# A change to a kernel

A Trainium2 kernel in raw Bass. Each change is traced through the code before it is run; then its result is given, and at the end why.

## The kernel

This version passes the check below. Parts that the changes do not touch are left out, as marked.

~~~python
import math
from contextlib import ExitStack
import concourse.bass as bass
from concourse import mybir
ALU = mybir.AluOpType
ACT = mybir.ActivationFunctionType
AX = mybir.AxisListType
F32 = mybir.dt.float32
F32R = mybir.dt.float32r
BF16 = mybir.dt.bfloat16
F16 = mybir.dt.float16
P = 128
B, SEQ, C = 8, 512, 256
CK = C // P
QT = SEQ // P
# ... lines 16 to 36 left out
def reach(eng, sem, value):
    if not isinstance(value, int) or value > 0:
        eng.wait_ge(sem, value)
# ... lines 40 to 52 left out
class AttentionWeights:
    def __init__(self, nc, ctx, w_q, w_kv, w_dense):
# ... lines 55 to 63 left out
        self.hi = ctx.enter_context(nc.semaphore("aw_hi"))
# ... lines 65 to 85 left out
    def parts(self, n, dst=None, stage=None):
        _, name, k, col, width = self.pieces[n]
# ... lines 88 to 92 left out
    def split_hi(self, act, n, dst=None, stage=None):
        raw, hi, _ = self.parts(n, dst, stage)
        self.wait_loaded(act, n)
        act.activation(hi, raw, ACT.Copy).then_inc(self.hi, 1)
    def split_lo(self, dve, n):
        raw, hi, lo = self.parts(n)
        dve.wait_ge(self.hi, n + 1)
        dve.tensor_tensor(lo, raw, as_f32(hi), ALU.subtract).then_inc(self.lo, 1)
    def split_lo_pool(self, pool, n, dst=None, stage=None):
        raw, hi, lo = self.parts(n, dst, stage)
        pool.wait_ge(self.hi, n + 1)
        pool.tensor_tensor(lo, raw, as_f32(hi), ALU.subtract).then_inc(self.lo_pool, 1)
class Constants:
    def __init__(self, nc, ctx, m):
        def sb(n, shape):
            return ctx.enter_context(nc.sbuf_tensor(n, shape, F32))
        def sem(n):
            return ctx.enter_context(nc.semaphore(n))
        self.m = m
        self.sim = sb("sim", [P, CK, E])
        self.sq = sb("sim_sq", [P, CK, E])
        self.norm = sb("sim_norm", [P, E])
        self.rnorm = sb("sim_rnorm", [P, E])
        self.simn = sb("sim_unit", [P, CK, E])
        self.gate = sb("gate_rows", [P, E])
        self.loaded, self.filled, self.squared = sem("const_loaded"), sem("const_filled"), sem("sim_squared")
        self.summed, self.copied, self.clamped = sem("sim_summed"), sem("sim_copied"), sem("sim_clamped")
        self.powered, self.unit = sem("sim_powered"), sem("sim_unit_ready")
        self.hi, self.lo = sem("sim_hi_ready"), sem("sim_lo_ready")
        self.gexp, self.gsum = sem("gate_exp_ready"), sem("gate_sum_ready")
    def load(self, sp, sim_matrix, gates):
        sp.dma_start(self.sim[:], sim_matrix.rearrange("(k p) e -> p k e", p=P)).then_inc(self.loaded, 16)
        sp.dma_start(self.gate[:], gates.partition_broadcast(P)).then_inc(self.loaded, 16)
    def fill(self, pool, ones):
        m, filled = self.m, self.filled
        pool.memset(ones, 1.0).then_inc(filled, 1)
        pool.memset(m.power[:], -0.5).then_inc(filled, 1)
        pool.memset(m.ident[:], 0.0).then_inc(filled, 1)
        pool.memset(m.causal[:], 0.0).then_inc(filled, 1)
        pool.iota(m.rank_i[:], pattern=[[-1, E]], base=E, channel_multiplier=0).then_inc(filled, 1)
        pool.wait_ge(filled, 5)
        pool.affine_select(out=m.ident[:], in_=m.ident[:], compare_op=ALU.not_equal, fill=1.0, base=0,
                           pattern=[[-1, P]], channel_multiplier=1).then_inc(filled, 1)
        pool.affine_select(out=m.causal[:, SEQ - P:], in_=m.causal[:, SEQ - P:], compare_op=ALU.is_ge, fill=MASKED, base=0,
                           pattern=[[-1, P]], channel_multiplier=1).then_inc(filled, 1)
        pool.tensor_scalar(m.rank[:], m.rank_i[:], 1.0 / 64, None, ALU.mult).then_inc(filled, 1)
        pool.wait_ge(filled, 8)
    def inverse_norm(self, pool):
        pool.wait_ge(self.copied, 1)
        pool.tensor_scalar(self.norm[:], self.norm[:], NORM_MIN ** 2, None, ALU.max).then_inc(self.clamped, 1)
        pool.wait_ge(self.clamped, 1)
        pool.tensor_tensor(self.rnorm[:], self.norm[:], self.m.power[:, 0:E], ALU.pow).then_inc(self.powered, 1)
    def sums(self, pe, sums, ones):
        pe.wait_ge(self.filled, 1)
        pe.wait_ge(self.squared, 1)
        for k in range(CK):
            last = pe.matmul(sums, ones, self.sq[:, k], start=(k == 0), stop=(k == CK - 1))
        last.then_inc(self.summed, 1)
    def squares(self, dve):
        dve.wait_ge(self.loaded, 32)
        dve.tensor_tensor(self.sq[:], self.sim[:], self.sim[:], ALU.mult).then_inc(self.squared, 1)
    def sigmoids(self, dve):
        dve.wait_ge(self.gexp, 1)
        dve.tensor_scalar(self.gate[:], self.gate[:], 1.0, None, ALU.add).then_inc(self.gsum, 1)
        dve.wait_ge(self.gsum, 1)
        dve.reciprocal(self.m.sig[:], self.gate[:]).then_inc(self.gsum, 1)
    def copy_sums(self, dve, sums):
        dve.wait_ge(self.summed, 1)
        dve.tensor_copy(self.norm[:], sums).then_inc(self.copied, 1)
    def units(self, dve):
        dve.wait_ge(self.powered, 1)
        for k in range(CK):
            last = dve.tensor_tensor(self.simn[:, k], self.sim[:, k], self.rnorm[:], ALU.mult)
        last.then_inc(self.unit, 1)
    def split_lo(self, dve):
        dve.wait_ge(self.unit, 1)
        dve.wait_ge(self.hi, CK)
        for k in range(CK):
            last = dve.tensor_tensor(self.m.simw[:, k, E:2 * E], self.simn[:, k], as_f32(self.m.simw[:, k, 0:E]),
                                     ALU.subtract)
        last.then_inc(self.lo, 1)
    def gate_exps(self, act):
        act.wait_ge(self.loaded, 32)
        act.activation(self.gate[:], self.gate[:], ACT.Exp, scale=-1.0).then_inc(self.gexp, 1)
    def split_hi(self, act):
        act.wait_ge(self.unit, 1)
        for k in range(CK):
            act.activation(self.m.simw[:, k, 0:E], self.simn[:, k], ACT.Copy).then_inc(self.hi, 1)
def ffn_slots(eng, slot):
    for T in range(TILES + 2):
# ... lines 183 to 193 left out
def ffn(nc, m, name, aw, sim_matrix, gates, q_proj, k_proj, v_proj, o_proj, x_in, out):
    with ExitStack() as ctx:
        def sb(n, shape, dt=F32):
            return ctx.enter_context(nc.sbuf_tensor(f"{name}_{n}", shape, dt))
        def ps(n):
            return ctx.enter_context(nc.psum_tensor(f"{name}_{n}", [P, 512], F32))
        def sem(n):
            return ctx.enter_context(nc.semaphore(f"{name}_{n}"))
        def mix_half(e, half):
            if e == 0 and half == 0:
                return wm[:, 0:CK * WIDE].rearrange("p (k n) -> p k n", k=CK)[:, :, 0:QKV]
            at = CK * WIDE + (2 * e + half - 1) * CK * QKV
# ... lines 206 to 252 left out
        p_sum = sb("prob_sum", [P, 1])
        p_rsum = sb("prob_rsum", [P, 1])
# ... lines 255 to 264 left out
        const = Constants(nc, ctx, m) if aw else None
        if aw:
            aw.place(nc, at, stage_out)
        if const:
            x_first, x_rest = [sem(f"x_first{i}") for i in range(3)], sem("x_rest")
        mix_loaded, out_loaded = m.mix_loaded, m.out_loaded
        w_hi, w_lo, w_lo_pool = m.w_hi, m.w_lo, m.w_lo_pool
        nth = 0 if const else 1
        stats_done, mv_done, var_done, rstd_done = sem("stats"), sem("mv"), sem("var_eps"), sem("rstd")
        y_done, ss_done, ss_min_done, rn_done = sem("y"), sem("y_ss"), sem("y_ss_min"), sem("y_rn")
        yT_tr, yT_hi, yT_lo = sem("yT_tr"), sem("yT_hi"), sem("yT_lo")
        sim_in, head_ready, dot_read, logit_done, top_done = sem("sim_in"), sem("head_rdy"), sem("dot_read"), sem("logit"), sem("top")
        pool_gate, key_top_done, g_exp_done = sem("pool_gate"), sem("key_top"), sem("g_exp")
        kept_done, rsum_done, w_done, w_out_done = sem("kept"), sem("g_rsum"), sem("w"), sem("w_out")
        mix_ready, mix_done, out_ready, out_done = sem("mix_rdy"), sem("mix_done"), sem("out_rdy"), sem("out_done")
        merged, v_hi, v_lo = sem("merged"), sem("v_hi"), sem("v_lo")
        qk_tr, qk_hi, qk_lo = sem("qk_tr"), sem("qk_hi"), sem("qk_lo")
        scores_ready, sbias_done, exp_done = sem("scores_rdy"), sem("sbias"), sem("exp")
        p_rsum_done = sem("p_rsum")
        pt_tr, pt_hi, pt_lo, av_ready = sem("pt_tr"), sem("pt_hi"), sem("pt_lo"), sem("av_rdy")
        av_half_done, av_done, av_hi, av_lo = sem("av_half"), sem("av"), sem("av_hi"), sem("av_lo")
        x_merged = sem("x_merged")
        if out is not None:
            stored = sem("stored")
# ... lines 289 to 322 left out
        def _(sp):
            def load_x(sp, sem, t0, t1):
                sp.dma_start(m.x[:, t0:t1, :], x_rows[:, t0:t1, :]).then_inc(sem, 16)
# ... lines 326 to 342 left out
            if const:
                x_rows = x_in.rearrange("b (t p) c -> p (b t) c", p=P)
                load_x(sp, x_first[0], 0, 1)
                const.load(sp, sim_matrix, gates)
            load_mix(0)
            if const:
# ... lines 349 to 351 left out
            if const:
# ... lines 353 to 357 left out
            if const:
# ... lines 359 to 362 left out
            if aw:
                for n in range(EARLY):
# ... lines 365 to 371 left out
                    src, _, _, _, width = aw.pieces[n]
# ... lines 373 to 382 left out
        def _(pe):
            def bank_free(T, i):
                p = i - RING if i != RING or not inside(T, 0) else -RING
                if not inside(T, 2):
                    reach(pe, mix_done, E * T + p + 1)
# ... lines 388 to 398 left out
            def transpose_y(T, t):
                pe.wait_ge(y_done, T + 1)
                reach(pe, qk_lo, T - 2)
# ... lines 402 to 406 left out
            def mix_first(T, t):
# ... lines 408 to 412 left out
                reach(pe, mix_done, E * (T - 1) + 1)
                n = 0
                for k in range(CK):
                    for h, wh in ((0, 0), (0, 1), (1, 0)):
                        moving = mix_half(0, 1)[:, k] if wh else gate_columns(slice(0, WIDE))[:, k]
# ... lines 418 to 448 left out
            def transpose_probs(T, t):
                pe.wait_ge(exp_done, T + 1)
                reach(pe, av_done, T)
                for j in range(t + 1):
                    last = pe.transpose(pt[:, j * P:(j + 1) * P], prob[:, j * P:(j + 1) * P], m.ident[:])
                last.then_inc(pt_tr, 1)
            def attend(T, t):
                pe.wait_ge(pt_hi, T + 1)
                pe.wait_ge(pt_lo, T + 1)
                pe.wait_ge(v_lo, T + 1)
                for j in range(t + 1):
                    for half in range(2):
                        last = pe.matmul(pt[:, 0:2 * P], v[:, j, half], pT[:, j].rearrange("p h q -> p (h q)"),
                                         start=(j == 0 and half == 0), stop=(j == t and half == 1))
                last.then_inc(av_ready, 1)
            def project(T, t, g, bank):
                if g == 0:
                    pe.wait_ge(av_lo, T + 1)
                if isinstance(T, int) and T == 0:
                    split_done(pe, E + g)
                bank_free(T + 2, g if not inside(T + 2, 0) else 3 * g + 2)
                for i, (h, wh) in enumerate(((0, 0), (1, 0), (0, 1))):
                    last = pe.matmul(bank[:], avT[:, t % 2, h], wo[:, g, wh], start=(i == 0), stop=(i == 2))
                last.then_inc(out_ready, 1)
            def slot(T, t):
                for e in range(E):
                    if inside(T, 0) and e > 0:
                        mix(T, t, e)
                    if e % 2 and inside(T, 2):
                        project(T - 2, (t + 2) % QT, e // 2, ring[out_bank(T, e // 2)])
                    if e == 0 and inside(T, -1):
                        transpose_y(T + 1, (t + 1) % QT)
                    if e == 2 and inside(T, -1):
                        mix_first(T + 1, (t + 1) % QT)
                    if e == 4 and inside(T, 1):
                        transpose_qk(T - 1, (t + 3) % QT)
                    if e == 6 and inside(T, 1):
                        scores(T - 1, (t + 3) % QT)
                    if e == 9 and inside(T, 1):
                        transpose_probs(T - 1, (t + 3) % QT)
                    if e == 12 and inside(T, 1):
                        attend(T - 1, (t + 3) % QT)
            if const:
                const.sums(pe, sc[:, 0:E], odd[:, 0, 0:P])
                pe.wait_ge(const.filled, 8)
            transpose_y(0, 0)
            mix_first(0, 0)
            ffn_slots(pe, slot)
        @block.vector
        def _(dve):
            def ln_stats(T, t):
                if const and isinstance(T, int) and T < QT:
                    dve.wait_ge(x_first[min(T, 2)], 16)
                elif const:
                    dve.wait_ge(x_rest, 16 * (B - 1))
                if T >= TILES:
                    dve.wait_ge(x_merged, T - TILES + 1)
                dve.bn_stats(stats[:, t % 2], tile_of(m.x, T % TILES)).then_inc(stats_done, 1)
            def ln_aggregate(T, t):
                dve.wait_ge(stats_done, T + 1)
                reach(dve, var_done, T - 1)
                settle(dve)
                dve.bn_aggr(mv[:, t % 2], stats[:, t % 2]).then_inc(mv_done, 1)
            def ln_apply(T, t):
                dve.wait_ge(rstd_done, T + 1)
                if T < TILES:
                    reach(dve, yT_tr, T - 1)
                    reach(dve, ss_done, T - 1)
                into = y[:, t % 2] if T < TILES else aw.z0[:, T - TILES]
                dve.tensor_scalar(into, tile_of(m.x, T % TILES), mv[:, t % 2, 0:1], rstd[:, t % 2:t % 2 + 1],
                                  ALU.subtract, ALU.mult).then_inc(y_done, 1)
            def split_y(T, t):
                dve.wait_ge(yT_hi, T + 1)
                dve.tensor_tensor(yT[:, t % 2, 1], tr[:, 0:C], as_f32(yT[:, t % 2, 0]), ALU.subtract).then_inc(yT_lo, 1)
            def gate_dot(T, t):
                dve.wait_ge(head_ready, T + 1)
                dve.tensor_copy(dot[:], head[:, QKV + E:WIDE]).then_inc(logit_done, 1)
                dve.wait_ge(logit_done, 3 * T + 1)
                dve.tensor_tensor(dot[:], head[:, QKV:QKV + E], dot[:], ALU.add).then_inc(dot_read, 1)
            def gate_logit(T, t):
                dve.wait_ge(dot_read, T + 1)
                dve.wait_ge(rn_done, T + 1)
                reach(dve, pool_gate, 9 * T)
                dve.scalar_tensor_tensor(logit[:], dot[:], y_rn[:, t % 2:t % 2 + 1], m.sig[:],
                                         ALU.mult, ALU.subtract).then_inc(logit_done, 1)
            def gate_top(T, t):
                dve.wait_ge(logit_done, 3 * T + 2)
                settle(dve)
# ... lines 537 to 541 left out
            def gate_kept(T, t):
                dve.wait_ge(pool_gate, 9 * T + 9)
                dve.wait_ge(g_exp_done, T + 1)
                dve.tensor_tensor(g_kept[:], g_exp[:], chosen[:], ALU.mult).then_inc(kept_done, 1)
# ... lines 546 to 548 left out
            def gate_rsum(T, t):
                dve.wait_ge(logit_done, 3 * T + 3)
                dve.reciprocal(g_rsum[:], g_sum[:]).then_inc(rsum_done, 1)
            def gate_weights(T, t):
                dve.wait_ge(rsum_done, T + 1)
                dve.tensor_scalar(w[:, t], g_kept[:], g_rsum[:, 0:1], None, ALU.mult).then_inc(w_done, 1)
            def sum_mix(T, t, e):
# ... lines 556 to 559 left out
                if e < 2:
                    reach(dve, merged, 2 * T - 2)
# ... lines 562 to 567 left out
                if e < 2:
                    dve.tensor_scalar(into, bank[:, 0:QKV], w[:, t, e:e + 1], None, ALU.mult).then_inc(mix_done, 1)
                else:
                    dve.scalar_tensor_tensor(into, bank[:, 0:QKV], w[:, t, e:e + 1], into,
                                             ALU.mult, ALU.add).then_inc(mix_done, 1)
            def sum_output(T, t, g, bank):
# ... lines 574 to 581 left out
                dve.scalar_tensor_tensor(x, bank[:, 0:C], wt[:, 2 * g:2 * g + 1], x, ALU.mult, ALU.add)
                if g == 0:
                    dve.tensor_scalar(odd[:, t % 2], bank[:, C:2 * C], wt[:, 1:2], None, ALU.mult).then_inc(out_done, 1)
                else:
                    dve.scalar_tensor_tensor(odd[:, t % 2], bank[:, C:2 * C], wt[:, 2 * g + 1:2 * g + 2], odd[:, t % 2],
                                             ALU.mult, ALU.add).then_inc(out_done, 1)
# ... lines 588 to 591 left out
            def score_max(T, t):
                n = (t + 1) * P
                dve.wait_ge(scores_ready, T + 1)
                reach(dve, pt_tr, T)
# ... lines 596 to 603 left out
            def prob_rsum(T, t):
                dve.wait_ge(exp_done, T + 1)
                dve.reciprocal(p_rsum[:], p_sum[:]).then_inc(p_rsum_done, 1)
            def output_weights(T, t):
                dve.wait_ge(p_rsum_done, T + 1)
                dve.tensor_scalar(w_out[:, t % 2], w[:, t], p_rsum[:, 0:1], 0.5, ALU.mult, ALU.mult).then_inc(w_out_done, 1)
            def sum_av(T, t):
                dve.wait_ge(av_ready, T + 1)
                dve.tensor_copy(av_half[:], pt[:, P:2 * P]).then_inc(av_half_done, 1)
                reach(dve, av_lo, T)
# ... lines 614 to 621 left out
            def slot(T, t):
                nxt, prev, nn = (t + 1) % QT, (t + 3) % QT, (t + 2) % QT
                for e in range(E):
# ... lines 625 to 657 left out
                    if inside(T, 1):
                        if e == 4:
                            split_qk(T - 1, prev)
                        if e == 7:
                            score_max(T - 1, prev)
                        if e == 9:
                            prob_rsum(T - 1, prev)
                        if e == 10:
                            split_probs(T - 1, prev)
                        if e == 11:
                            output_weights(T - 1, prev)
                        if e == 13:
                            sum_av(T - 1, prev)
                    if aw and T == TILES and e in EARLY_LO:
                        aw.split_lo(dve, EARLY - 2 + EARLY_LO.index(e))
            if const:
                const.squares(dve)
            ln_stats(0, 0)
            ln_aggregate(0, 0)
            if const:
                const.copy_sums(dve, sc[:, 0:E])
                const.sigmoids(dve)
            ln_apply(0, 0)
            if const:
                const.units(dve)
            split_y(0, 0)
            if const:
                const.split_lo(dve)
# ... lines 686 to 701 left out
        def _(act):
            def y_squares(T, t):
                act.wait_ge(y_done, T + 1)
                reach(act, ss_min_done, T - 1)
                reach(act, ss_done, T)
# ... lines 707 to 714 left out
            def gate_exp(T, t):
                act.wait_ge(pool_gate, 9 * T + 3)
                reach(act, kept_done, T)
                act.activation(g_exp[:], gated[:], ACT.Exp, bias=neg_max[:, 0:1]).then_inc(g_exp_done, 1)
            def exponentials(T, t):
                n = (t + 1) * P
                act.wait_ge(sbias_done, T + 1)
                reach(act, p_rsum_done, T)
                act.activation(prob[:, 0:n], prob[:, 0:n], ACT.Exp, bias=s_bias[:, 0:1], scale=-1.0,
                               accum_out=p_sum[:, 0:1]).then_inc(exp_done, 1)
# ... lines 725 to 755 left out
            if const:
                const.gate_exps(act)
            y_squares(0, 0)
            split_y(0, 0)
            if const:
                const.split_hi(act)
                act.wait_ge(const.lo, 1)
            act.activation(gate_columns(slice(QKV, WIDE)), as_f32(m.simw[:]), ACT.Copy).then_inc(sim_in, 1)
# ... lines 764 to 770 left out
        def _(pool):
            def ln_rstd(T, t):
                pool.wait_ge(mv_done, T + 1)
                reach(pool, rstd_done, T)
# ... lines 775 to 777 left out
                reach(pool, y_done, T - 1)
                pool.tensor_tensor(rstd[:, t % 2:t % 2 + 1], var_eps[:], m.power[:, 0:1], ALU.pow).then_inc(rstd_done, 1)
            def y_rnorm(T, t):
                pool.wait_ge(ss_done, T + 1)
                reach(pool, rn_done, T)
# ... lines 783 to 785 left out
                reach(pool, logit_done, 3 * (T - 2) + 2)
                pool.tensor_tensor(y_rn[:, t % 2:t % 2 + 1], y_ss_min[:], m.power[:, 0:1], ALU.pow).then_inc(rn_done, 1)
            def gate_choice(T, t):
                n = 9 * T
                pool.wait_ge(top_done, T + 1)
                reach(pool, g_exp_done, T)
                reach(pool, kept_done, T)
                settle(pool)
                pool.tensor_scalar(idle[:], top[:, 0:1], 0.0, None, ALU.is_le).then_inc(pool_gate, 1)
                pool.tensor_scalar(neg_max[:], top[:, 0:1], 0.0, -1.0, ALU.max, ALU.mult).then_inc(pool_gate, 1)
# ... lines 796 to 799 left out
                pool.tensor_tensor(at_rank[:], at_second[:], m.rank[:], ALU.mult).then_inc(pool_gate, 1)
# ... lines 801 to 803 left out
            def gate_chosen(T, t):
# ... lines 805 to 808 left out
                pool.tensor_scalar(fallback[:], key[:], key_top[:, 1:2], idle[:, 0:1], ALU.is_ge, ALU.mult).then_inc(pool_gate, 1)
                pool.wait_ge(pool_gate, n + 8)
                pool.tensor_tensor(chosen[:], fallback[:], active[:], ALU.add).then_inc(pool_gate, 1)
            def merge_qkv(T, t):
                a = acc[:, t % 2]
                pool.wait_ge(mix_done, E * T + E)
                reach(pool, qk_tr, T)
                pool.tensor_tensor(qkv[:, 0:2 * H], a[:, 0, 0:2 * H], a[:, 1, 0:2 * H], ALU.add).then_inc(merged, 1)
                reach(pool, v_lo, T)
# ... lines 818 to 838 left out
            def slot(T, t):
                nxt, prev, nn = (t + 1) % QT, (t + 3) % QT, (t + 2) % QT
# ... lines 841 to 844 left out
                if inside(T, 1):
                    merge_qkv(T - 1, prev)
                    split_v(T - 1, prev)
# ... lines 848 to 860 left out
                if inside(T, 1):
                    split_av(T - 1, prev)
# ... lines 863 to 867 left out
            if const:
                const.fill(pool, odd[:, 0, 0:P])
            ln_rstd(0, 0)
            if const:
                const.inverse_norm(pool)
# ... lines 873 to 881 left out
LAST_LAG = 4
PROB_SCALE = 2.0 ** 15
# ... lines 884 to 898 left out
def use_index(b, h, place):
    n = [i for i, (uh, up, _) in enumerate(USES) if (uh, up) == (h, place)][0]
    return len(PROLOGUE) + ITEM_USES * b + n
def use_of(b, what):
    if what in NEXT_ITEM:
        return len(PROLOGUE) + ITEM_USES * (b - 1) + [w for _, _, w in USES].index(what) if not (
            isinstance(b, int) and b == 0) else PROLOGUE.index(what)
    return len(PROLOGUE) + ITEM_USES * b + [w for _, _, w in USES].index(what)
def attention_slots(slot):
    def run(eng):
        for b in range(B):
            for h in range(HEADS):
                slot(b, h)
        for h in range(LAST_LAG):
            slot(B, h)
    return run
def turn_of(i):
    return QT - 1 - i
def unit(b, h, lag):
    item, head = (b, h - lag) if h >= lag else (b - 1, h - lag + HEADS)
    number = item * HEADS + head
    if isinstance(b, int) and not 0 <= number < B * HEADS:
        return None
    return item, head, number
def attention(nc, m, aw):
    with ExitStack() as ctx:
        def sb(n, shape, dt=F32):
            return ctx.enter_context(nc.sbuf_tensor(f"attn_{n}", shape, dt))
        def ps(n):
            return ctx.enter_context(nc.psum_tensor(f"attn_{n}", [P, 512], F32))
        def sem(n):
            return ctx.enter_context(nc.semaphore(f"attn_{n}"))
        kT_at = nc.sbuf_base
        kT = nc.alloc_sbuf_tensor_at("attn_kT", [P, GROUPS, HL, SEQ], F32R, offset=kT_at)
        sb("early_space", [P, aw.words()])
        wk, wv, wq = aw.early["wk"], aw.early["wv"], aw.early["wq"]
        wd = sb("wd", [P, HL, 1, HEADS * C], F32R)
        stats = sb("ln_stats", [P, QT, 6])
        mv = sb("ln_mean_var", [P, QT, 2])
        var_eps = sb("ln_var_eps", [P, QT])
        rstd = sb("ln_rstd", [P, QT])
        z = nc.alloc_sbuf_tensor_at("attn_z", [P, QT, C], F32, offset=kT_at)
        zT = sb("zT", [P, HL, CK, SEQ], F32R)
        v = sb("v", [P, QT, HL, K_COLS], F32R)
# ... lines 943 to 949 stand in the diff
        turned_long = sb("turned_long", [P, 2, HL * 7 * P], F16)
        turned_short = sb("turned_short", [P, 3, HL * 3 * P], F16)
        stage = nc.alloc_sbuf_tensor_at("attn_dense_stage", [P, LATE - 1, Q_COLS], F32, offset=nc.sbuf_base)
        pT_long = sb("probsT_long", [P, HL, LONG_COLS], F32R)
        pT_short = sb("probsT_short", [P, HL, SHORT_COLS], F32R)
        cT = sb("ctxT", [P, HL, SEQ], F32R)
        pj = [ps(f"projections{i}") for i in range(2)]
        sc = [ps(f"scores{i}") for i in range(QT - 1)]
# ... lines 958 to 963 stand in the diff
        p_hi, p_lo = sem("prob_hi"), sem("prob_lo")
        t_landed = [sem(f"turned{i}") for i in range(QT // 2)]
        long_cast, short_cast = sem("long_probsT"), sem("short_probsT")
        c_ready, c_hi, c_lo = sem("c_ready"), sem("c_hi"), sem("c_lo")
        d_ready, x_added = sem("d_ready"), sem("x_added")
        block = ctx.enter_context(nc.Block())
        def use_halves(n, what):
            bank = pj[n % 2]
            if what[0] == "z":
                at = slice(what[1] * 2 * P, (what[1] + 1) * 2 * P)
                return bank[:].rearrange("p (k n) -> p k n", k=CK), zT[:, 0, :, at], zT[:, 1, :, at]
            if what[0] == "q":
                return bank[:], qT[:, what[1] % 2, 0], qT[:, what[1] % 2, 1]
            if what[0] == "k":
                return bank[:], kT[:, what[1], 0], kT[:, what[1], 1]
            pair, j = what[1:]
            at = slice(pair * 2 * D, (pair + 1) * 2 * D)
            return bank[:, 0:2 * D], v[:, j, 0, at], v[:, j, 1, at]
        def prob_halves(i):
            at = HL * PROB_AT[i]
            return prob[:, at:at + HL * (i + 1) * P]
        def prob_half(half, i):
            return prob_halves(i).rearrange("p (j h k) -> p j h k", h=HL, k=P)[:, :, half]
        def pair_of(i):
            return i // 2
        def pair_columns(pair):
            at, to = HL * PROB_AT[2 * pair], HL * (PROB_AT[2 * pair + 1] + (2 * pair + 2) * P)
            return prob[:, at:to]
        def turned(n, pair):
            return turned_long[:, n % 2] if pair else turned_short[:, n % 3]
        def landed(n, i):
            at = HL * (PROB_AT[i] - PROB_AT[i // 2 * 2])
            return turned(n, pair_of(i))[:, at:at + HL * (i + 1) * P]
        def cast(n, i):
            blocks = (pT_long if pair_of(i) else pT_short)[:].rearrange("p h (b q) -> p b h q", q=P)
            first = n % 2 + (0 if i % 2 else 2)
            return blocks[:, first:first + 4 * i + 1:4]
        def in_tail(n):
            return n >= B * HEADS - LAST_LAG
        def ctx_bank(n):
            return pj[0] if in_tail(n) and n % 2 else cx
        def ctx_half(n, half):
            return zT[:, half, 0] if in_tail(n) and n % 2 else cT[:, half]
        def scores_bank(i):
            return sc[turn_of(i) % (QT - 1)]
        def done_of(n, i):
            return QT * n + turn_of(i) + 1
# ... lines 1011 to 1013 left out
        def _(sp):
# ... lines 1015 to 1019 left out
            for n in range(B * HEADS):
                for pair in (1, 0):
                    sp.wait_ge(p_lo, done_of(n, 2 * pair))
                    if pair:
                        reach(sp, long_cast, 2 * (n - 1))
                    else:
                        reach(sp, short_cast, 2 * (n - 2))
# ... lines 1027 to 1029 left out
        def _(pe):
# ... lines 1031 to 1035 left out
            def project(b, n, what):
                reach(pe, pj_lo, n - 1)
                bank = pj[n % 2]
                if what[0] == "z":
                    for t in (2 * what[1], 2 * what[1] + 1):
                        reach(pe, z_done, (b - 1) * QT + t + 1)
# ... lines 1042 to 1056 left out
            def scores(u, i):
# ... lines 1058 to 1061 left out
                reach(pe, s_max, done_of(n, QT - 1) if i == 0 else done_of(n - 1, 0 if i == QT - 1 else i))
# ... lines 1063 to 1072 left out
            def attend(u):
                b, h, n = u
                long = h % 2 == 0
                pe.wait_ge(long_cast if long else short_cast, 2 * (n // 2 * 2 + 2))
# ... lines 1077 to 1080 left out
                reach(pe, c_lo, n - 1 if in_tail(n) else n)
# ... lines 1082 to 1084 left out
                buffer, blocks = (pT_long, QT) if long else (pT_short, 2)
# ... lines 1086 to 1090 left out
            def dense(u, member):
                b, h, n = u
                half, first = 1 - h % 2, h // 2 * 2
# ... lines 1094 to 1097 left out
                if first == 0 and member == 0:
                    reach(pe, x_added, 2 * b - half)
                for t in range(2):
                    at = (member + (0 if t else 2)) * P
                    row = (first + member) * C
                    mm = product(dn[half][:, t * C:(t + 1) * C], lambda a: ctx_half(n, a)[:, at:at + P],
# ... lines 1104 to 1107 left out
            def slot(b, h):
                now, last = unit(b, h, 0), unit(b, h, LAST_LAG)
# ... lines 1110 to 1115 left out
                if now:
                    scores(now, 3)
                    scores(now, 2)
                place("B")
                if now:
                    scores(now, 1)
                    scores(now, 0)
                place("C")
                done = last if b < B else unit(b, h, LAST_LAG + 1) if h else None
# ... lines 1125 to 1132 left out
                    dense(last, 0)
                    dense(last, 1)
            for n, what in enumerate(PROLOGUE):
                project(0, n, what)
            attention_slots(slot)(pe)
        @block.vector
        def _(dve):
            def layer_norm(b, t):
                T = (b - 1) * QT + t
                dve.bn_stats(stats[:, t], tile_of(m.x, b * QT + t)).then_inc(stats_done, 1)
                dve.wait_ge(stats_done, T + 1)
                reach(dve, var_done, T - QT + 1)
                settle(dve)
                dve.bn_aggr(mv[:, t], stats[:, t]).then_inc(mv_done, 1)
            def layer_norm_apply(b, t):
                T = (b - 1) * QT + t
                dve.wait_ge(rstd_done, T + 1)
                if b > 1:
                    dve.wait_ge(pj_ready, use_of(b - 1, ("z", t // 2)) + 1)
                dve.tensor_scalar(z[:, t], tile_of(m.x, b * QT + t), mv[:, t, 0:1], rstd[:, t:t + 1],
                                  ALU.subtract, ALU.mult).then_inc(z_done, 1)
            def split(n, what):
                raw, hi, lo = use_halves(n, what)
                dve.wait_ge(pj_hi, n + 1)
                if what[0] == "q":
                    dve.scalar_tensor_tensor(lo, raw, SCALE, as_f32(hi), ALU.mult, ALU.subtract).then_inc(pj_lo, 1)
                else:
                    dve.tensor_tensor(lo, raw, as_f32(hi), ALU.subtract).then_inc(pj_lo, 1)
            def score_max(u, i):
                _, h, n = u
                dve.wait_ge(s_ready, QT * n + turn_of(i) + 1)
                reach(dve, p_lo, done_of(n - 1, i))
                at, width = PROB_AT[i], (i + 1) * P
                raw = scores_bank(i)[:, 0:width]
                row = m.causal[:, SEQ - width:]
                if i == 0:
                    dve.tensor_tensor(expo[:, 0:P], scores_bank(0)[:, P:2 * P], row, ALU.add).then_inc(s_summed, 1)
                    dve.wait_ge(s_summed, n + 1)
                    row = expo[:, 0:P]
                settle(dve)
# ... lines 1173 to 1186 stand in the diff
                at, width = PROB_AT[i], (i + 1) * P
                dve.scalar_tensor_tensor(prob_half(1, i), expo[:, at:at + width].rearrange("p (j k) -> p j k", k=P),
                                         p_factor[:, h % 2, i:i + 1], prob_half(0, i),
                                         ALU.mult, ALU.subtract).then_inc(p_lo, 1)
            def split_context(u):
                _, h, n = u
                dve.wait_ge(c_hi, n + 1)
                dve.scalar_tensor_tensor(ctx_half(n, 1), ctx_bank(n)[:], 1.0 / PROB_SCALE, as_f32(ctx_half(n, 0)),
                                         ALU.mult, ALU.subtract).then_inc(c_lo, 1)
            def add_to_x(b, half):
                dve.wait_ge(d_ready, 2 * b + 2 - half)
                x = m.x[:, b * QT + 2 * half:b * QT + 2 * half + 2, :].rearrange("p t c -> p (t c)")
                dve.tensor_tensor(x, x, dn[half][:], ALU.add).then_inc(x_added, 1)
            def slot(b, h):
                now, prev, last = unit(b, h, 0), unit(b, h, 1), unit(b, h, LAST_LAG)
                def place(p):
                    what = projections(h).get(p)
# ... lines 1204 to 1210 stand in the diff
                    score_max(now, 3)
                if last:
                    split_context(last)
                if now:
                    score_max(now, 2)
# ... lines 1216 to 1223 stand in the diff
                if not (isinstance(b, int) and b >= B - 1):
                    if 8 <= h < 12:
                        layer_norm(b + 1, h - 8)
                    if 9 <= h < 13:
                        layer_norm_apply(b + 1, h - 9)
                place("F")
                if h == LAST_LAG - 2 and last and b < B or h == LAST_LAG - 1 and b == B:
                    add_to_x(b - 1, 1)
                if h == LAST_LAG - 1 and last:
                    add_to_x(b - 1, 0)
            for n, what in enumerate(PROLOGUE):
                split(n, what)
            attention_slots(slot)(dve)
        @block.scalar
        def _(act):
            def split(n, what):
                raw, hi, _ = use_halves(n, what)
                act.wait_ge(pj_ready, n + 1)
                act.activation(hi, raw, ACT.Copy, scale=SCALE if what[0] == "q" else 1.0).then_inc(pj_hi, 1)
            def exponential(u, i):
                _, h, n = u
                act.wait_ge(s_max, done_of(n, i))
                at, width = PROB_AT[i], (i + 1) * P
                act.activation(expo[:, at:at + width], expo[:, at:at + width], ACT.Exp, bias=s_bias[:, h % 2, i:i + 1],
# ... lines 1248 to 1254 stand in the diff
                               scale=p_factor[:, h % 2, i:i + 1]).then_inc(p_hi, 1)
            def split_context(u):
                _, h, n = u
                act.wait_ge(c_ready, n + 1)
                act.activation(ctx_half(n, 0), ctx_bank(n)[:], ACT.Copy, scale=1.0 / PROB_SCALE).then_inc(c_hi, 1)
            def slot(b, h):
                now, prev, last = unit(b, h, 0), unit(b, h, 1), unit(b, h, LAST_LAG)
                def place(p):
                    what = projections(h).get(p)
                    if what and has_projection(b, h, what):
                        split(use_index(b, h, p), what)
                if prev:
                    for i in reversed(range(QT)):
                        split_probs(prev, i)
                if last:
                    split_context(last)
                if now:
                    exponential(now, 3)
                    exponential(now, 2)
                place("B")
                if now:
                    exponential(now, 1)
                place("C")
                if now:
                    exponential(now, 0)
                place("D")
                place("E")
                place("F")
                if b == 0 and h < 2:
                    for n in (EARLY + 2 * h, EARLY + 2 * h + 1):
                        aw.split_hi(act, n, wd, stage)
            for n, what in enumerate(PROLOGUE):
                split(n, what)
# ... lines 1288 to 1293 stand in the diff
                reach(pool, rstd_done, T - QT + 1)
                settle(pool)
                pool.tensor_scalar(var_eps[:, t:t + 1], mv[:, t, 1:2], LN_EPS, None, ALU.add).then_inc(var_done, 1)
                pool.wait_ge(var_done, T + 1)
                reach(pool, z_done, T - QT + 1)
                pool.tensor_tensor(rstd[:, t:t + 1], var_eps[:, t:t + 1], m.power[:, 0:1], ALU.pow).then_inc(rstd_done, 1)
            def cast_turned(u, i):
                b, h, n = u
                pool.wait_ge(t_landed[pair_of(i)], 16 * (n + 1))
                reach(pool, c_ready, n // 2 * 2 - 1 if pair_of(i) else n // 2 * 2)
                pool.tensor_copy(cast(n, i), landed(n, i).rearrange("p (j h q) -> p j h q", h=HL, q=P)).then_inc(
                    long_cast if pair_of(i) else short_cast, 1)
            def slot(b, h):
                if b == 0 and h < 2:
                    for n in (EARLY + 2 * h, EARLY + 2 * h + 1):
                        aw.split_lo_pool(pool, n, wd, stage)
                if b == 0 and h == 1:
                    pool.wait_ge(aw.lo_pool, EARLY - 2 + LATE)
                long, short = unit(b, h, 2), unit(b, h, 3)
                if long and long[2] + 1 < B * HEADS:
                    pool.wait_ge(p_lo, done_of(long[2] + 1, 0))
                if short and h % 2 == 0:
                    cast_turned(short, 1)
                    cast_turned(short, 0)
                if long:
                    cast_turned(long, 3)
                    cast_turned(long, 2)
                if short and h % 2:
                    cast_turned(short, 1)
# ... lines 1323 to 1328 stand in the diff
    with ExitStack() as ctx:
        def sb(n, shape, dt=F32):
            return ctx.enter_context(nc.sbuf_tensor(n, shape, dt))
        m = Resident()
        m.x = sb("x", [P, TILES, C])
        m.ident = sb("ident", [P, P])
        m.causal = sb("causal_row", [P, SEQ], BF16)
        m.power = sb("power", [P, E])
        m.rank_i = sb("rank_i", [P, E], mybir.dt.int32)
        m.rank = sb("rank", [P, E])
        m.sig = sb("sigmoid_gates", [P, E])
        m.simw = sb("sim_weights", [P, CK, 2 * E], F32R)
        m.mix_loaded = [ctx.enter_context(nc.semaphore(f"mix_loaded{i}")) for i in range(MIX_IN_FLIGHT)]
        m.out_loaded = [ctx.enter_context(nc.semaphore(f"out_loaded{i}")) for i in range(OUT_IN_FLIGHT)]
        m.w_hi, m.w_lo, m.w_lo_pool = [ctx.enter_context(nc.semaphore(n)) for n in ("w_hi", "w_lo", "w_lo_pool")]
        m.aw = AttentionWeights(nc, ctx, w_q, w_kv, w_dense)
        ffn(nc, m, "ffn1", m.aw, sim_matrix, gates, q_proj, k_proj, v_proj, o_proj, x_in, None)
        attention(nc, m, m.aw)
        ffn(nc, m, "ffn2", None, None, None, q_proj, k_proj, v_proj, o_proj, None, out)
_INS = ["L0_attn_x", "L0_attn_w_q", "L0_attn_w_kv", "L0_attn_w_dense", "L0_ffn_sim_matrix", "L0_ffn_gates",
        "L0_ffn_q_proj", "L0_ffn_k_proj", "L0_ffn_v_proj", "L0_ffn_o_proj"]
def kernel(**inputs):
    import numpy as _np
    import concourse.bacc as _bacc
    from concourse import mybir as _mybir
    from concourse.bass_utils import run_bass_kernel_spmd as _run
    nc = _bacc.Bacc("TRN2", target_bir_lowering=False, num_devices=1)
    arrays, args = {}, []
    for name in _INS:
        a = _np.ascontiguousarray(inputs[name])
        arrays[f"in_{name}_dram"] = a
        args.append(nc.dram_tensor(f"in_{name}_dram", a.shape, _mybir.dt.from_np(a.dtype), kind="ExternalInput").ap())
    out = nc.dram_tensor("out_0_dram", (B, SEQ, C), F32, kind="ExternalOutput").ap()
    program(nc, args, out)
    r = _run(nc, [arrays], core_ids=[0])
    return r.results[0]["out_0_dram"]
~~~

## The check

Each version is built for the chip and then run in the instruction-level simulator with its race detector on. The run must end, and the outputs must be finite and agree with the reference within bounds. A version can fail by a data race, a semaphore race, a deadlock, NaN or inf, wrong values, a read of memory that it has not written, or a refusal by the build. The simulator fills memory that was never written with NaN and refuses most reads of bytes that still belong to an earlier tile.

## Change 1, to the kernel above

~~~diff
--- before.py
+++ after.py
@@ -943,7 +943,7 @@
         qT = sb("qT", [P, 2, HL, SEQ], F32R)
         s_bias = sb("score_neg_max", [P, 2, QT])
         p_sum = sb("prob_sum", [P, 2, QT])
-        p_rsum = sb("prob_rsum", [P, 2, QT])
+        scale_rows = sb("prob_scale", [P, 2])
         expo = sb("exponentials", [P, PROB_COLS])
         p_factor = sb("prob_factor", [P, 2, QT])
         prob = sb("probs", [P, HL * PROB_COLS], F16)
@@ -958,6 +958,7 @@
         cx = ps("ctx")
         dn = [ps("dense0"), ps("dense1")]
         stats_done, mv_done, var_done, rstd_done, z_done = sem("stats"), sem("mv"), sem("var_eps"), sem("rstd"), sem("z")
+        scaled, r_scaled = sem("prob_scale_set"), sem("prob_sum_scaled")
         pj_ready, pj_hi, pj_lo = sem("pj_ready"), sem("pj_hi"), sem("pj_lo")
         s_summed = sem("s_summed")
         s_ready, s_max, e_done, r_done = sem("s_ready"), sem("s_max"), sem("exp"), sem("rsum")
@@ -1173,14 +1174,6 @@
                 dve.tensor_tensor_reduce(expo[:, at:at + width], raw, row,
                                          -1.0, BIGGEST, ALU.add, ALU.min,
                                          s_bias[:, h % 2, i:i + 1]).then_inc(s_max, 1)
-            def prob_rsum(u, i):
-                _, h, n = u
-                dve.wait_ge(e_done, done_of(n, i))
-                half = slice(i, i + 2)
-                dve.reciprocal(p_rsum[:, h % 2, half], p_sum[:, h % 2, half]).then_inc(r_done, 1)
-                dve.wait_ge(r_done, 4 * n + 3 - i)
-                dve.tensor_scalar(p_factor[:, h % 2, half], p_rsum[:, h % 2, half], PROB_SCALE, None,
-                                  ALU.mult).then_inc(r_done, 1)
             def split_probs(u, i):
                 _, h, n = u
                 dve.wait_ge(p_hi, done_of(n, i))
@@ -1204,7 +1197,6 @@
                     if what and has_projection(b, h, what):
                         split(use_index(b, h, p), what)
                 if prev:
-                    prob_rsum(prev, 0)
                     for i in reversed(range(QT)):
                         split_probs(prev, i)
                 if now:
@@ -1216,8 +1208,6 @@
                     score_max(now, 1)
                     score_max(now, 0)
                 place("B")
-                if now:
-                    prob_rsum(now, 2)
                 place("C")
                 place("D")
                 place("E")
@@ -1248,7 +1238,7 @@
                                scale=-1.0, accum_out=p_sum[:, h % 2, i:i + 1]).then_inc(e_done, 1)
             def split_probs(u, i):
                 _, h, n = u
-                act.wait_ge(r_done, 4 * n + 4 - i // 2 * 2)
+                act.wait_ge(r_done, 2 * n + 2 - i // 2)
                 reach(act, t_landed[pair_of(i)], 16 * n)
                 at, width = PROB_AT[i], (i + 1) * P
                 act.activation(prob_half(0, i), expo[:, at:at + width].rearrange("p (j k) -> p j k", k=P), ACT.Copy,
@@ -1288,6 +1278,13 @@
             attention_slots(slot)(act)
         @block.gpsimd
         def _(pool):
+            def prob_factor(u, i):
+                _, h, n = u
+                half = slice(i, i + 2)
+                pool.wait_ge(e_done, done_of(n, i))
+                reach(pool, p_lo, done_of(n - 2, i))
+                pool.tensor_tensor(p_factor[:, h % 2, half], scale_rows[:], p_sum[:, h % 2, half],
+                                   ALU.divide).then_inc(r_done, 1)
             def ln_rstd(b, t):
                 T = (b - 1) * QT + t
                 pool.wait_ge(mv_done, T + 1)
@@ -1323,6 +1320,12 @@
                     cast_turned(short, 0)
                 if 8 <= h < 12 and not (isinstance(b, int) and b >= B - 1):
                     ln_rstd(b + 1, h - 8)
+                now = unit(b, h, 0)
+                if now:
+                    prob_factor(now, 2)
+                    prob_factor(now, 0)
+            pool.memset(scale_rows[:], PROB_SCALE).then_inc(scaled, 1)
+            pool.wait_ge(scaled, 1)
             attention_slots(slot)(pool)
 def program(nc, inputs, out):
     x_in, w_q, w_kv, w_dense, sim_matrix, gates, q_proj, k_proj, v_proj, o_proj = inputs
~~~

### Trace

1. The hunks, in order.
- `p_rsum` [P,2,QT] (32 bytes a partition) goes; `scale_rows` [P,2] (8 bytes) takes its place in the allocation list.
- Semaphores `scaled` and `r_scaled` are added.
- The vector engine's `prob_rsum` definition goes: two `r_done` increments per half, `e_done` waits, `p_rsum` and `p_factor` writes.
- The calls `prob_rsum(prev, 0)` and `prob_rsum(now, 2)` go from the vector slot.
- The scalar engine's `split_probs` wait becomes `2 * n + 2 - i // 2`.
- GpSimd gains `prob_factor`, which reads `scale_rows` and `p_sum`, writes `p_factor` and increments `r_done` once.
- The GpSimd slot calls it for halves 2 and 0 at its end; a `memset` of `scale_rows` and a wait on `scaled` come before the slots.

2. Allocation. `p_rsum` has no remaining printed use in `attention`; the `p_rsum` in `ffn` is another tensor. The footprint cannot grow from 32 to 8 bytes. Could later tensors shift to an offset off a 32-byte boundary? `turned_long` and `turned_short` come later and appear to be DMA targets; the Trainium skill asks, in its DMA page, for 32-byte SBUF alignment for a hardware transpose. The DMA line is among those left out, and how `sbuf_tensor` rounds is not printed. No failure follows from printed lines; it remains a residual doubt. Element alignment of F32 and F16 holds after an 8-byte tensor in any case.

3. Semaphores. `scaled` has one increment, by `memset`, and one wait at 1, both on GpSimd. `r_scaled` is never used. `ffn` alone creates more semaphores in its own `ExitStack` than `attention` names here, so two more are modest.

4. Operands of `prob_factor`. `scale_rows[:]` is [P,2]; `p_sum[:, h % 2, half]` with `half = slice(i, i + 2)` is [P,2]; the output is [P,2]. All are F32 in SBUF, so the ban on GpSimd touching PSUM is not met. `ALU.divide` in a GpSimd `tensor_tensor`: the Trainium skill does not say whether it is accepted. The kernel already uses `ALU.pow` there, which shows only that non-trivial operations exist on that path. Some doubt stays. Value: 32768 / sum, where the old code formed reciprocal times 32768; they agree to rounding. `scale_rows` is filled by `pool.memset(scale_rows[:], PROB_SCALE)` and `pool.wait_ge(scaled, 1)` completes it before the first slot.

5. `r_done` counts. `done_of(n, i)` is 4n + (3 − i) + 1. Unit 0: half 2 waits `e_done` at 2 (rows 3 and 2 finished) and makes `r_done` 1; half 0 waits at 4 and makes it 2. The scalar engine for i = 3, 2 waits 2·0 + 2 − 1 = 1, and for i = 1, 0 waits 2. Unit 5: half 2 makes 11, half 0 makes 12; the waits are 11 and 12. Unit 127 (eight items of 16 heads): 255 and 256, and GpSimd issues 128·2 = 256 increments. Only GpSimd increments `r_done` now. Could half 0's increment arrive before half 2's and satisfy 2n+1 early? Half 0 itself waits on `e_done`, and the Trainium skill says of GpSimd that each core begins instruction N+1 only after its share of N, while an instruction completes when all eight cores are done. Hence half 0 cannot complete before half 2. Closed.

6. Readers of `p_factor`. The scalar engine reads it after the `r_done` wait. The vector `split_probs` waits `dve.wait_ge(p_hi, done_of(n, i))`, and the matching `p_hi` increment belongs to a scalar instruction behind that `r_done` wait. Both reads are ordered through semaphores.

7. Overwriting `p_factor`. Unit n writes the column set last read by unit n−2. `reach(pool, p_lo, done_of(n - 2, i))`: n = 0, i = 2 gives −6, skipped; n = 1, i = 0 gives 0, skipped; n = 2, i = 2 gives 2, rows 3 and 2 of unit 0; i = 0 gives 4, all rows; n = 127, i = 0 gives 4·125 + 4 = 504. `p_lo` follows `p_hi`, so the scalar reads of n−2 are covered as well.

8. `p_sum`. It is written by `accum_out=p_sum[:, h % 2, i:i + 1]` with `e_done`, which GpSimd waits for. The next write to the same columns is the exponential of unit n+2. Formerly the vector engine's order protected it; is anything left? In slot n+1 the scalar engine runs `split_probs(prev, i)` for unit n, whose last rows wait `r_done` ≥ 2n + 2, the completion of GpSimd's read. Exponentials of n+2 follow in slot n+2 on that same queue. Closed by that wait.

9. Waits removed with the block. The vector engine lost its `e_done` waits. What else depended on them? `score_max` for unit n writes `s_bias` and `expo`. `expo` is held by `reach(dve, p_lo, done_of(n - 1, i))`. `s_bias[h % 2]` was last read by the exponential of n−2; `p_lo` of n−1 implies `p_hi` of n−1, which implies `r_done` ≥ 2(n−1) + 1, which implies `e_done` ≥ 4(n−1) + 2, past every exponential of n−2. The scalar engine's read of `expo` in `split_probs` also keeps its `e_done` order through `r_done`. Closed.

10. Deadlock: GpSimd now sits on the softmax path. In slot n it first waits `p_lo` for unit n−1, then does casts, then `prob_factor(n)`. `p_lo` of n−1 needs `r_done` of n−1, issued at the end of GpSimd slot n−1, so the loop steps back one unit. The cast of long unit n−2 waits `c_ready`: for n = 6 it casts unit 4 and needs 3, attends 0, 1, 2; attend 2 is due in PE slot 6. PE scores of unit 6 need `s_max` of units 5 and 6; `score_max(6, 3)` needs `p_lo` of unit 5, hence `r_done` from GpSimd slot 5. Nothing there needs GpSimd slot 6. Attend 2 needs `long_cast` 2·(2+2) = 8, casts of units 0 to 3, and unit 3 is cast in GpSimd slot 5 ahead of `prob_factor(5)`. The exact place of `attend` in the PE slot is left out, but no printed wait of it reaches forward.

11. Other edges of the cycle search. SP's transfer of unit n into the short buffer waits `short_cast` 2(n−2), casts through n−3, done in GpSimd slot n before its `prob_factor`. The scalar wait `t_landed` 16·n for unit n needs transfer n−1, which needs short casts through n−4 and long casts through n−3, both by GpSimd slot n−1. `ln_rstd` in slots 8 to 11 precedes `prob_factor(now, ...)` and waits `mv_done` from the same vector slot, after `score_max`, which needs only the previous unit's factor. In slots 0 and 1 `aw.split_lo_pool` waits on `aw.hi` from the end of the same scalar slot; scalar slot 1 needs `r_done` 2, issued in GpSimd slot 0. In the tail `unit(B, h, 0)` gives number ≥ 128 and returns None, so no extra call is made. No cycle.

12. Weighing. The riskiest new access is GpSimd's read of `p_sum` against the exponential two units later, closed by `act.wait_ge(r_done, 2 * n + 2 - i // 2)`; the riskiest ordering is GpSimd's casts ahead of the factor, closed in steps 10 and 11. The counts, shapes and first writes agree. What stays open is acceptance of `ALU.divide` on GpSimd and the rounding of the smaller allocation, neither of which the printed lines show failing. The forecast is a pass.

Verdict before the run: it passes the check (chance of passing: 85 in 100).

### Result

The version was refused by the build.

~~~text
AssertionError: tensor_tensor on nc.gpsimd: divide with in0 dt.float32, in1 dt.float32 and out dt.float32 has no Pool-engine datapath: with a floating-point out the Pool engine runs only pow, or add, subtract and mult on floating-point inputs (neuron-cc: NCC_IBIR766 "the Pool engine only supports pow/add/subtract/mult for float TensorTensor", or NCC_IXCG966 / NCC_IXCG083 when in0 is a 32- or 64-bit integer); use nc.vector.tensor_tensor
  line 1329, in _: attention_slots(slot)(pool)
  line 911, in run: slot(b, h)
  line 1325, in slot: prob_factor(now, 2)
  line 1286, in prob_factor: pool.tensor_tensor(p_factor[:, h % 2, half], scale_rows[:], p_sum[:, h % 2, half],
~~~

## Trying a fix

The build refuses `prob_factor`: its `tensor_tensor` on GpSimd divides `scale_rows` by `p_sum`, all float32, while the message allows a floating-point output only pow, add, subtract and mult there. The first call, `prob_factor(now, 2)`, meets the assertion. Step 4 left this acceptance open. The added `ALU.divide` line is the fault; moving the factor off the vector engine is not. A repair must form 32768 / sum on GpSimd with accepted operations. Since 32768 / s equals (s / 32768) to the power -1, a `mult` and a `pow` suffice, with a completion wait between them, for which the unused `r_scaled` serves. Taking the message's advice of `nc.vector` would undo the move. No other printed GpSimd instruction divides.

~~~diff
--- before.py
+++ after.py
@@ -1284,6 +1284,9 @@
                 pool.wait_ge(e_done, done_of(n, i))
                 reach(pool, p_lo, done_of(n - 2, i))
-                pool.tensor_tensor(p_factor[:, h % 2, half], scale_rows[:], p_sum[:, h % 2, half],
-                                   ALU.divide).then_inc(r_done, 1)
+                pool.tensor_scalar(p_factor[:, h % 2, half], p_sum[:, h % 2, half], 1.0 / PROB_SCALE, None,
+                                   ALU.mult).then_inc(r_scaled, 1)
+                pool.wait_ge(r_scaled, 2 * n + 2 - i // 2)
+                pool.tensor_tensor(p_factor[:, h % 2, half], p_factor[:, h % 2, half], scale_rows[:],
+                                   ALU.pow).then_inc(r_done, 1)
             def ln_rstd(b, t):
                 T = (b - 1) * QT + t
@@ -1325,5 +1328,5 @@
                     prob_factor(now, 2)
                     prob_factor(now, 0)
-            pool.memset(scale_rows[:], PROB_SCALE).then_inc(scaled, 1)
+            pool.memset(scale_rows[:], -1.0).then_inc(scaled, 1)
             pool.wait_ge(scaled, 1)
             attention_slots(slot)(pool)
~~~

Both operations are among the kernel's existing GpSimd forms. `r_scaled` reaches 2n + 1 after half 2 and 2n + 2 after half 0, matching its wait; `r_done` keeps one increment per half, after the factor is final. The `p_lo` wait still precedes the first write of `p_factor`, and scaling by a power of two is exact. Remaining risks are a fault hidden by the build refusal, in slot order or in the smaller allocation's alignment, and pow rounding. A pass is likely. Chance of passing: 87 in 100.

The patched version failed with a data race.

~~~text
RaceCondition: Single-core race (core 0)
READ(ffn1_out_stage) without proper synchronization with prior op WRITE(attn_prob_scale) which is Pool instruction #705, but this READ is only synchronized with Pool instructions through #704.
Prior Instruction I-27946 :  PL Memset out=[dt.float32@attn_prob_scale_set:[[2, 128], [1, 2]]] mode=Const constant=3212836864  update:S[attn_prob_scale_set]++1
Current Instruction I-13218 :  PE Matmult out=[dt.float32@attn_projections0_set:[[512, 128], [1, 128]]] in=[dt.float32@ident_set:[[128, 128], [1, 128]], dt.float32@ffn1_out_stage_set:[[2048, 128], [1, 128]]] start_tensor_calc=True stop_tensor_calc=True is_transpose=True tile_size=(128, 128) tile_position=(0, 0) 
~~~

### A second try, on top of the first

The first fault is gone: the build accepts the `mult` and `pow`, and a race it hid now shows. The Pool `memset` of `attn_prob_scale`, writing -1.0, has no wait before it. Its bytes overlap `ffn1_out_stage`, which a PE transpose into `attn_projections0` reads; likely this is `aw.z0` in the prologue. PE is synchronised only through Pool instruction 704, and the memset is 705, so the fill can destroy the transpose's input. The change's memset ahead of `attention_slots(slot)(pool)` set it off: `p_rsum`, formerly in that place, was first written after `e_done`. The repair tried here is to order the fill after the prologue. The `e_done` wait of the first `prob_factor` does so through `s_max` and `s_ready`.

~~~diff
--- before.py
+++ after.py
@@ -1283,4 +1283,7 @@
                 half = slice(i, i + 2)
                 pool.wait_ge(e_done, done_of(n, i))
+                if n == 0 and i == 2:
+                    pool.memset(scale_rows[:], -1.0).then_inc(scaled, 1)
+                    pool.wait_ge(scaled, 1)
                 reach(pool, p_lo, done_of(n - 2, i))
                 pool.tensor_scalar(p_factor[:, h % 2, half], p_sum[:, h % 2, half], 1.0 / PROB_SCALE, None,
@@ -1328,6 +1331,4 @@
                     prob_factor(now, 2)
                     prob_factor(now, 0)
-            pool.memset(scale_rows[:], -1.0).then_inc(scaled, 1)
-            pool.wait_ge(scaled, 1)
             attention_slots(slot)(pool)
 def program(nc, inputs, out):
~~~

For unit 0 and half 2, `e_done` at 2 follows the scalar exponentials, the vector maxima and PE scores, which PE issues after every prologue projection. The fill is therefore ordered after the transpose, and `scaled` still gets one increment, completed before the first `pow`. No wait is added that can block. At the end, the transfer queue's last `p_lo` wait covers the Pool reads. The remaining risk is another overlap or slot-order fault not yet reached. Chance of passing: 86 in 100.

The patched version passed the check.

The run confirms both repairs together for the check; the patched version was not run on a chip. The operation pair cures the refusal, and the moved fill cures the race. GpSimd keeps the factor at the price of one more instruction and wait per half. "has no wait before it" holds only inside `attention`, since `ffn` has earlier Pool waits. That the overlapped bytes are `aw.z0` was a guess at left-out lines, marked likely. That the transpose belongs to a prologue projection, on which the order of the moved fill rests, is inferred too: the lines of `project` that issue it are left out.

## Why change 1 failed

With a floating-point output, GpSimd `tensor_tensor` runs pow, or add, subtract and mult on floating-point inputs. This rule comes from the build's message. Before the change, the vector engine formed the factor with `dve.reciprocal` and a multiply, so the rule was not met.

The refusal hid a second fault, whose rule comes from the race message. The bytes of a new tensor may be an earlier block's storage that is still being read. Its first write must be ordered after the last such read, even when the writing engine has finished its own earlier work.

`p_rsum` stood in the same place of the allocation list and needed no extra care: its first write came after an `e_done` wait. A fill ahead of all slots had lost that order. The patched version gives it back.

On a chip. The build refuses this version, so no program exists and nothing reaches a chip.

The trace in hindsight. Step 4 went wrong. It raised the right question, "whether it is accepted", noted that `ALU.pow` "shows only that non-trivial operations exist on that path", and left the matter as "some doubt". Step 12 again called it open and still forecast a pass.

The printed code gives a strong hint: the floating-point GpSimd `tensor_tensor` calls use `ALU.add`, `ALU.subtract`, `ALU.mult` and `ALU.pow`. Where GpSimd needs an inverse root it raises to −0.5 through `m.power`, while reciprocals stay on the vector engine. `divide` was the one operation without a precedent.

The trace also missed the race. Step 2 compared sizes and alignment but did not ask who still uses the bytes. Step 4 ordered the `memset` before its own readers only, and step 12's "first writes agree" is false for it. The printed `alloc_sbuf_tensor_at` calls and `aw.place(nc, at, stage_out)` hint that storage is shared, though the overlap itself shows only in the message.

Step 5's "eight items of 16 heads" rests on a value of `HEADS` that is not printed; its formula holds for any number of units. The recounted waits in steps 6 to 9 hold.

To carry over. When a change moves a floating-point operation from the vector engine to a GpSimd `tensor_tensor`, check the ALU operation itself against what that engine accepts: pow, add, subtract and mult, and not divide. Legal dtype, shape and memory do not settle it. When it also gives a tensor an earlier first write, check that this write is ordered after every engine's last use of the former contents of those bytes.
